# A change to a kernel

A Trainium2 kernel in raw Bass. Each change is traced through the code before it is run; then its result is given, and at the end why.

## The inputs

From the reference program:

~~~python
kernel_name = 'mk_metaformer_d4_conv_nchw256_r4_7f0809'
~~~

The reference program's inputs, by name, type and shape:

~~~text
x: float32 [8, 64, 32, 32]
L0_conv_w_qkv: float32 [768, 64]
L0_conv_w_out: float32 [64, 256]
L0_conv_b_out: float32 [64]
L0_ffn_Wg: float32 [64, 8]
L0_ffn_bg: float32 [8]
L0_ffn_W1: float32 [8, 64, 256]
L0_ffn_b1: float32 [8, 256]
L0_ffn_W2: float32 [8, 256, 64]
L0_ffn_b2: float32 [8, 64]
L1_conv_W: float32 [64, 64]
L1_conv_b: float32 [64]
L1_ffn_gate_w: float32 [64, 8]
L1_ffn_gate_b: float32 [8]
L1_ffn_W1: float32 [8, 64, 128]
L1_ffn_b1: float32 [8, 128]
L1_ffn_W2: float32 [8, 128, 64]
L1_ffn_b2: float32 [8, 64]
L2_conv_ln_w: float32 [64]
L2_conv_ln_b: float32 [64]
L2_conv_skip_scale: float32 [1]
L2_conv_proj_w: float32 [64, 64]
L2_conv_proj_b: float32 [64]
L2_conv_W_in: float32 [8, 66]
L2_conv_conv_w: float32 [48, 1, 3]
L2_conv_conv_b: float32 [48]
L2_conv_dt_bias: float32 [2]
L2_conv_A_log: float32 [2]
L2_conv_D: float32 [2]
L2_conv_rms_w: float32 [16]
L2_conv_W_out: float32 [16, 8]
L2_ffn_Wg: float32 [64, 8]
L2_ffn_bg: float32 [8]
L2_ffn_W1: float32 [8, 64, 256]
L2_ffn_b1: float32 [8, 256]
L2_ffn_W2: float32 [8, 256, 64]
L2_ffn_b2: float32 [8, 64]
L3_conv_w_reduce: float32 [64, 64]
L3_conv_w_span: float32 [9, 64]
L3_conv_gamma: float32 [64]
L3_conv_beta: float32 [64]
L3_ffn_Wr: float32 [64, 8]
L3_ffn_br: float32 [8]
L3_ffn_ln_g: float32 [8, 64]
L3_ffn_ln_b: float32 [8, 64]
L3_ffn_W1: float32 [8, 64, 256]
L3_ffn_b1: float32 [8, 256]
L3_ffn_W2: float32 [8, 256, 64]
L3_ffn_b2: float32 [8, 64]
~~~

## The kernel

This version passes the check below. Parts that the changes do not touch are left out, as marked.

~~~python
from contextlib import ExitStack
import numpy as np
import concourse.bass as bass
from concourse import mybir
FP32 = mybir.dt.float32
I32 = mybir.dt.int32
BF16 = mybir.dt.bfloat16
ALU = mybir.AluOpType
ACT = mybir.ActivationFunctionType
AX = mybir.AxisListType
B, C, S = 8, 64, 1024
R = 2
P = R * C
Q = B // R
# ... lines 15 to 21 left out
SPLIT, DM, DIN, DST, NH, HD = 8, 8, 16, 16, 2, 8
# ... lines 23 to 39 left out
HIDDEN = {"L0": 2, "L1": 1, "L2": 2, "L3": 2}
def columns():
    sizes = [("ident", P), ("center", P), ("mean64", P), ("ones64", P), ("mean16", P),
             ("pairs", P), ("heads", P), ("rank", E), ("eps5", 1), ("eps6", 1),
             ("l0_wkT", 256), ("l0_wvT", 256), ("l0_wq", 128), ("l0_woT", 128), ("l0_bo", 1),
             ("l1_wT", C), ("l1_b", C)]
    for name, blocks in HIDDEN.items():
        sizes += [(name + "_wg", R * E), (name + "_bg", E), (name + "_w1", E * blocks * 128),
                  (name + "_w2", E * blocks * C), (name + "_b1", E * blocks), (name + "_b2", E)]
# ... lines 49 to 71 left out
def build(nc, x_dram, w_dram, seg_dram, out_dram):
    ctx = ExitStack()
    with ctx:
# ... lines 75 to 80 left out
        X = sb("X", [P, Q * S])
        XN = sb("XN", [P, Q * S])
# ... lines 83 to 90 left out
        end_dram = nc.dram_tensor("scratch_end", (P, NCH), FP32, kind="Internal").ap()
        gate_dram = nc.dram_tensor("scratch_g", (len(HIDDEN), NT, R, E, T), FP32, kind="Internal").ap()
        PS = ctx.enter_context(nc.psum_tensor("PS", [P, 8, T], FP32))
        def w(name, lo=0, hi=None, rows=slice(None)):
            at, n = COLS[name]
            return W[rows, at + lo:at + (n if hi is None else hi)]
# ... lines 97 to 248 left out
        with nc.Block() as block:
            @block.sync
            def _(sp):
                xv = x_dram.rearrange("(q r) c s -> (r c) q s", r=R)
                for r in range(R):
                    src = x_dram.rearrange("(q r) c s -> r c q s", r=R)[r]
                    sp.dma_start(X[half(r), :].rearrange("c (q s) -> c q s", q=Q), src).then_inc(loaded.sem, 16)
# ... lines 256 to 268 left out
        def layer_norm(dst, src, eps, affine=None):
# ... lines 270 to 272 left out
            with nc.Block() as block:
                @block.tensor
                def _(pe):
                    with pe.Fori(0, NT // FLY) as i:
                        for k in range(FLY):
                            pe.wait_ge(ln_normed.sem, ln_normed.at(i * FLY + (k + 1 - FLY)))
                            nc.tensor.matmul(PS[:, k, :], w("center"), tile(src, i * FLY + k),
                                             start=True, stop=True).then_inc(ln_centered.sem, 1)
                        for k in range(FLY):
                            pe.wait_ge(ln_squared.sem, ln_squared.at(i * FLY + (k + 1)))
                            nc.tensor.matmul(PS[:, FLY + k, :], w("mean64"), SQ[:, k, :],
                                             start=True, stop=True).then_inc(ln_varied.sem, 1)
                @block.scalar
                def _(act):
                    act.preload_act_table_set(LN_EXP)
                    with act.Fori(0, NT // FLY) as i:
                        for k in range(FLY):
                            act.wait_ge(ln_centered.sem, ln_centered.at(i * FLY + (k + 1)))
                            nc.scalar.activation(SQ[:, k, :], PS[:, k, :], ACT.Square)\
                                .then_inc(ln_squared.sem, 1)
                        for k in range(FLY):
                            act.wait_ge(ln_varied.sem, ln_varied.at(i * FLY + (k + 1)))
                            nc.scalar.activation(LOG[:, k, :], PS[:, FLY + k, :], ACT.Ln, bias=w(eps))\
                                .then_inc(ln_log.sem, 1)
                        for k in range(FLY):
                            act.wait_ge(ln_log.sem, ln_log.at(i * FLY + (k + 1)))
                            nc.scalar.activation(INV[:, k, :], LOG[:, k, :], ACT.Exp, scale=-0.5)\
                                .then_inc(ln_inverted.sem, 1)
                @block.vector
                def _(dve):
                    with dve.Fori(0, NT // FLY) as i:
                        for k in range(FLY):
                            dve.wait_ge(ln_inverted.sem, ln_inverted.at(i * FLY + (k + 1)))
                            if affine is None:
                                nc.vector.tensor_tensor(tile(dst, i * FLY + k), PS[:, k, :], INV[:, k, :],
                                                        ALU.mult).then_inc(ln_normed.sem, 1)
                            else:
                                nc.vector.tensor_tensor(NRM[:, k, :], PS[:, k, :], INV[:, k, :],
                                                        ALU.mult).then_inc(ln_scaled.sem, 1)
                                dve.wait_ge(ln_scaled.sem, ln_scaled.at(i * FLY + (k + 1)))
                                nc.vector.tensor_scalar(tile(dst, i * FLY + k), NRM[:, k, :], w(affine[0]),
                                                        w(affine[1]), ALU.mult, ALU.add)\
                                    .then_inc(ln_normed.sem, 1)
            for c in (ln_centered, ln_squared, ln_varied, ln_log, ln_inverted, ln_normed):
                c.base += NT
            if affine:
                ln_scaled.base += NT
        def experts(layer, over_all=False, norms=1):
            blocks = HIDDEN[layer]
            NB = E * blocks
            NORMS = norms
            renorm = norms == 2
            G = T // TOK
            GR = G * R
            a = Arena()
            XS, H = a.take(2, T), a.take(4, R * T)
            XE = a.take(2, T) if renorm else XS
            WB, TMP, SUM = a.take(2, E, T), a.take(2, T), a.take(2, T)
            RT = a.take(2, T)
            gates = gate_dram[sorted(HIDDEN).index(layer)]
            SQ, CEN, VAR, INV, NEWT = (a.take(T) for _ in range(5))
            L, M, SC, S1, S2, GATE = (a.take(GR, E) for _ in range(6))
            EX, EY = a.take(GR, E + 1), a.take(GR, E + 1)
            M1, M2, W1, W2 = (a.take(GR) for _ in range(4))
            D = EX[:, :, E:E + 1].rearrange("p a b -> p (a b)")
            GATES = GATE.rearrange("p (g r) e -> p g (r e)", r=R)
            NEWTON = 2 + 3 * 3
            RANK, WEIGH = 11 + (2 if over_all else 1), 3 + (6 if over_all else 2)
            SIDE = 7
            NBAT = NB // 2
            if renorm:
                pe_at = {0: "center", 1: "vary", 3.5: "logits", 4: "center2", 5: "vary2", 6.5: "turn"}
                act_at = {0: "square", 4: "bend square2", 6.5: "rows"}
                dve_at = {-1: "keep", 0: "start 3", 1: "3 3 norm", 3: "rank", 4: "keep2 weigh start2 3",
                          5: "3 3 norm2"}
            elif norms == 1:
                pe_at = {0: "center", 1: "vary", 4.5: "logits", 6.5: "turn"}
                act_at = {0: "square", 5: "bend", 6.5: "rows"}
                dve_at = {-1: "keep", 0: "start 3", 1: "3", 2: "3 norm", 4: "rank", 5: "weigh"}
            else:
                pe_at = {0: "logits", 2.5: "turn"}
                act_at = {1: "bend", 2.5: "rows"}
                dve_at = {1: "rank", 3: "weigh"}
            def over(m):
                return m.unsqueeze(2).to_broadcast([P, GR, E])
            with nc.Block() as block:
                @block.sync
                def _(sp):
                    def spread(p):
                        k = p % 2
                        sp.wait_ge(g_rows.sem, g_rows.at(p + 1))
                        sp.dma_start(gates[p].rearrange("r e t -> (r e) t"), RT[0:GW, k, :])\
                            .then_inc(g_kept.sem, 16)
                        sp.wait_ge(g_kept.sem, g_kept.at((p + 1) * 16))
                        if p > 1:
                            sp.wait_ge(e_scaled.sem, e_scaled.at((p - 1) * E))
                        for lo, hi, done in ((0, EARLY, e_first[k]), (EARLY, E, e_rest[k])):
                            for r in range(R):
                                sp.dma_start(WB[half(r), k, lo:hi, :],
                                             gates[p, r:r + 1, lo:hi, :].to_broadcast([C, hi - lo, T]))\
                                    .then_inc(done.sem, 16)
                    def input_of(t):
                        if t > 1:
                            sp.wait_ge(e_hidden.sem, e_hidden.at((t - 1) * NB))
                        sp.dma_start(XS[:, t % 2, :], XN[:, t * T:(t + 1) * T]).then_inc(e_input[t % 2].sem, 16)
                    if not norms:
                        input_of(0)
                        input_of(1)
                    spread(0)
                    for t in range(NT - 1):
                        if not norms and t + 2 < NT:
                            input_of(t + 2)
                        spread(t + 1)
                @block.gpsimd
                def _(pool):
                    def tile_of(t, k):
                        for e in range(1, E):
                            pool.wait_ge(e_scaled.sem, e_scaled.at(t * E + (e + 1)))
                            if e > 1:
                                pool.wait_ge(e_added.sem, e_added.at(t * (E - 1) + (e - 1)))
                            nc.gpsimd.tensor_tensor(SUM[:, k, :], SUM[:, k, :], TMP[:, e % 2, :], ALU.add)\
                                .then_inc(e_added.sem, 1)
                    with pool.Fori(0, NT // 2) as i:
                        for k in range(2):
                            tile_of(i * 2 + k, k)
                @block.tensor
                def _(pe):
                    mm = nc.tensor.matmul
                    def center(p, k, n):
                        if n:
                            pe.wait_ge(g_taken.sem, g_taken.at(p + 1))
                        else:
                            pe.wait_ge(g_rows.sem, g_rows.at(p))
                        mm(PS[:, SIDE, :], w("center"), XS[:, k, :] if n else tile(X, p),
                           start=True, stop=True).then_inc(ln_centered.sem, 1)
                    def vary(p, k, n):
                        pe.wait_ge(ln_squared.sem, ln_squared.at(p * NORMS + (n + 1)))
                        mm(PS[:, SIDE, :], w("mean64"), SQ, start=True, stop=True).then_inc(ln_varied.sem, 1)
                    def logits(p, k, turn=None):
                        if norms:
                            pe.wait_ge(ln_normed.sem, ln_normed.at(p * NORMS + 1))
                        else:
                            pe.wait_ge(e_input[k].sem, e_input[k].at((turn + 1) * 16))
                            pe.wait_ge(g_rows.sem, g_rows.at(p))
                        for g in range(G):
                            last = mm(PS[:, SIDE, g * R * E:(g + 1) * R * E], XS[:, k, g * TOK:(g + 1) * TOK],
                                      w(layer + "_wg"), start=True, stop=True)
                        last.then_inc(g_logits.sem, 1)
                    def transpose(p, k):
                        if renorm:
                            pe.wait_ge(ln_taken.sem, ln_taken.at((p + 1) * (2 * NORMS)))
                        pe.wait_ge(g_split.sem, g_split.at(p + 1))
                        for g in range(G):
                            last = mm(PS[0:GW, SIDE, g * TOK:(g + 1) * TOK], GATES[:, g, :], w("ident"),
                                      start=True, stop=True)
                        last.then_inc(g_turned.sem, 1)
                    def prepare(what, p, k, turn):
                        if what == "center":
                            center(p, k, 0)
                        elif what == "vary":
                            vary(p, k, 0)
                        elif what == "logits":
                            logits(p, k, turn)
                        elif what == "center2":
                            center(p, k, 1)
                        elif what == "vary2":
                            vary(p, k, 1)
                        elif what == "turn":
                            transpose(p, k)
                    def up(t, k, b):
                        if norms and b == 0:
# ... lines 444 to 449 left out
                    def tile_of(t, k, i, more=True):
                        def down(b):
                            e, part = divmod(b, blocks)
# ... lines 453 to 455 left out
                            for r in range(R):
                                last = mm(PS[half(r), 4 + e % 2, :], w(layer + "_w2", b * C, (b + 1) * C),
                                          H[:, b % 4, r * T:(r + 1) * T], start=part == 0, stop=part == blocks - 1)
                            if part == blocks - 1:
                                last.then_inc(e_out.sem, 1)
                        for n in range(NBAT):
# ... lines 462 to 467 left out
                            if more:
                                prepare(pe_at.get(n), t + 1, 1 - k, i + k)
                            down(2 * n)
                            down(2 * n + 1)
                            if more:
                                prepare(pe_at.get(n + 0.5), t + 1, 1 - k, i + k)
                    for b in sorted(pe_at):
                        if pe_at[b] == "turn":
                            up(0, 0, 0)
                            up(0, 0, 1)
                        prepare(pe_at[b], 0, 0, 0)
# ... lines 479 to 484 left out
                def _(act):
# ... lines 486 to 490 left out
                    def bend(p):
# ... lines 492 to 496 left out
                    def rows(p, k, first):
# ... lines 498 to 501 left out
                    def prepare(steps, p, k, first=False):
                        for what in steps.split():
                            if what == "square":
                                square(p, 0)
                            elif what == "bend":
                                bend(p)
                            elif what == "square2":
                                square(p, 1)
                            elif what == "rows":
                                rows(p, k, first)
# ... lines 512 to 515 left out
                    def tile_of(t, k, more=True):
                        for n in range(NBAT):
                            if more:
                                prepare(act_at.get(n - 0.5, ""), t + 1, 1 - k)
# ... lines 520 to 525 left out
                            if more:
                                prepare(act_at.get(n, ""), t + 1, 1 - k)
                    for b in sorted(act_at):
                        if act_at[b] == "rows":
                            bend_up(0, 0)
                            bend_up(0, 1)
                        prepare(act_at[b], 0, 0, first=True)
# ... lines 533 to 538 left out
                def _(dve):
                    v = nc.vector
                    rank_of = w("rank").unsqueeze(1).to_broadcast([P, GR, E])
# ... lines 542 to 544 left out
                    def invert(p, k, n, chain, what):
                        step = chain.step
                        if what.startswith("start"):
                            dve.wait_ge(ln_varied.sem, ln_varied.at(p * NORMS + (n + 1)))
                            v.tensor_scalar(VAR, PS[:, SIDE, :], w("eps5"), None, ALU.add).then_inc(ln_taken.sem, 1)
# ... lines 550 to 562 left out
                    def rank(p):
# ... lines 564 to 570 left out
                        for src, m, sel in ((L, M1, S1), (M, M2, S2)):
                            step(v.tensor_reduce(m, src, AX.X, ALU.max))
                            step(v.tensor_tensor(SC, src, over(m), ALU.is_equal))
                            step(v.tensor_tensor(SC, SC, rank_of, ALU.mult))
                            step(v.tensor_reduce(W1, SC, AX.X, ALU.max))
# ... lines 576 to 583 left out
                    def weigh(p):
# ... lines 585 to 587 left out
                        if over_all:
# ... lines 589 to 591 left out
                            step(v.tensor_reduce(M1, EX[:, :, 0:E], AX.X, ALU.add))
# ... lines 593 to 602 left out
                    def prepare_all(p, k):
                        chains = [Chain(dve, ln_newton, p * (NORMS * NEWTON) + n * NEWTON) for n in range(NORMS)]
                        norm = [0]
                        def run(steps):
                            for what in steps.split():
                                if what in ("keep", "keep2"):
                                    keep(p, int(what == "keep2"))
                                elif what == "rank":
                                    rank(p)
                                elif what == "weigh":
                                    weigh(p)
# ... lines 614 to 618 left out
                    def tile_of(t, k, i, more=True):
                        prepare = prepare_all(t + 1, 1 - k)
                        if more:
                            prepare(dve_at.get(-1, ""))
                        for e in range(E):
# ... lines 624 to 633 left out
                            if more:
                                prepare(dve_at.get(e, ""))
                        dve.wait_ge(e_added.sem, e_added.at((t + 1) * (E - 1)))
                        v.tensor_tensor(tile(X, t), tile(X, t), SUM[:, k, :], ALU.add).then_inc(e_fold.sem, 1)
                    prepare = prepare_all(0, 0)
                    for e in sorted(dve_at):
                        prepare(dve_at[e])
# ... lines 641 to 645 left out
            if not norms:
# ... lines 647 to 664 left out
        def linear_attention():
# ... lines 666 to 672 left out
            with nc.Block() as block:
                @block.sync
                def _(sp):
                    for k in range(2):
                        sp.dma_start(XIN[:, k, :], XN[:, k * S:(k + 1) * S]).then_inc(a_input[k].sem, 16)
                    with sp.Fori(0, Q // 2 - 1) as i:
                        for k in range(2):
                            sp.wait_ge(a_out.sem, a_out.at((i * 2 + k + 1) * 2))
                            sp.dma_start(XIN[:, k, :], XN[:, bass.ds(i * (2 * S) + (k + 2) * S, S)])\
# ... lines 682 to 684 left out
                def _(pe):
# ... lines 686 to 693 left out
                    def pair(q, k, i, more=True):
                        XS = XIN[:, k, :]
                        def turn(u):
# ... lines 697 to 707 left out
                        turn(0)
                        k_of(q, k, 2)
                        turn(1)
                        k_of(q, k, 3)
                        turn(2)
                        turn(3)
# ... lines 714 to 775 left out
                def _(dve):
                    v = nc.vector
                    def pair(q, more=True):
                        def maximum(u, q=q):
                            dve.wait_ge(a_k.sem, a_k.at(q * NU + (u + 1)))
                            v.tensor_reduce(NM[:, u:u + 1], wide(2 * (u % 2)), AX.X, ALU.max, negate=True)\
# ... lines 782 to 812 left out
                        for h in range(2):
                            dve.wait_ge(a_out.sem, a_out.at(q * 2 + (h + 1)))
                            xt = X[:, bass.ds(q * S + h * T, T)]
                            v.scalar_tensor_tensor(xt, PS[:, 4 + h, :], w("l0_bo"), xt, ALU.add, ALU.add)\
                                .then_inc(a_done.sem, 1)
                    for u in range(2):
                        dve.wait_ge(a_k.sem, a_k.at(u + 1))
                        v.tensor_reduce(NM[:, u:u + 1], wide(2 * u), AX.X, ALU.max, negate=True)\
# ... lines 821 to 824 left out
        def similarity():
# ... lines 826 to 833 left out
            pe_at = {1: "mapped", 3: "norm"}
            act_at = {1: "square", 5: "root"}
            dve_at = {2: "shift", 4: "guard", 6: "unit"}
# ... lines 837 to 845 left out
            with nc.Block() as block:
                @block.sync
                def _(sp):
                    for k in range(2):
                        sp.dma_start(XS[:, k, :], XN[:, k * S:(k + 1) * S]).then_inc(s_input[k].sem, 16)
                    with sp.Fori(0, Q // 2 - 1) as i:
                        for k in range(2):
                            sp.wait_ge(s_unit.sem, s_unit.at(i * 2 + (k + 1)))
                            sp.dma_start(XS[:, k, :], XN[:, bass.ds(i * (2 * S) + (k + 2) * S, S)])\
                                .then_inc(s_input[k].sem, 16)
                @block.tensor
                def _(pe):
                    mm = nc.tensor.matmul
                    def prepare(what, q, k, turn):
                        if what == "mapped":
                            pe.wait_ge(s_input[k].sem, s_input[k].at((turn + 1) * 16))
                            pe.wait_ge(s_chain.sem, s_chain.at(q))
                            for r in range(R):
                                for m in range(JS):
                                    last = mm(PS[:, 4 + r, m * C:(m + 1) * C],
                                              XS[half(r), k, m * TOK:(m + 1) * TOK],
                                              w("l1_wT", rows=half(r)), start=True, stop=True)
# ... lines 868 to 899 left out
                    pairs(pe, body, prepare, pe_at)
                @block.scalar
                def _(act):
                    act.preload_act_table_set(LN_EXP)
                    def prepare(what, q, k, turn):
                        if what == "square":
                            act.wait_ge(s_input[k].sem, s_input[k].at((turn + 1) * 16))
# ... lines 907 to 920 left out
                    pairs(act, body, prepare, act_at)
                @block.vector
                def _(dve):
                    v = nc.vector
                    def prepare(what, q, k, turn):
# ... lines 926 to 938 left out
                    def body(q, k, beside):
# ... lines 940 to 947 left out
                        for h in range(2):
                            xt = X[:, bass.ds(q * S + h * T, T)]
                            v.tensor_tensor(xt, PS[:, 6 + h, :], xt, ALU.add).then_inc(s_done.sem, 1)
                    pairs(dve, body, prepare, dve_at)
        TM = T
        def mamba_project():
# ... lines 954 to 968 left out
            with nc.Block() as block:
# ... lines 970 to 987 left out
                def _(pool):
# ... lines 989 to 995 left out
                    for r in range(R):
                        step(nc.gpsimd.tensor_copy(WIN[half(r), r, :], w("m_win", rows=half(r))))
                @block.tensor
                def _(pe):
                    mm = nc.tensor.matmul
                    for q in range(Q):
                        for h in range(2):
                            last = mm(PS[:, 4 + h, :], w("m_wdt", q * P, (q + 1) * P),
                                      XN[:, q * S + h * T:q * S + (h + 1) * T], start=q == 0, stop=q == Q - 1)
# ... lines 1005 to 1007 left out
                    with pe.Fori(0, Q) as q:
                        for u, (r, k) in enumerate(UNITS):
                            pe.wait_ge(m_raw.sem, m_raw.at(q * NU + (u - 3)))
                            for h in range(2):
                                last = mm(PS[:, 2 * (u % 4) + h, :], WIN[:, r, k * P:(k + 1) * P],
                                          XN[:, bass.ds(q * S + h * T, T)], start=True, stop=True)
# ... lines 1014 to 1108 left out
        def mamba_scan():
# ... lines 1110 to 1128 left out
            QUADS = [slice(g * CHUNK, (g + 1) * CHUNK) for g in range(SQ4)]
# ... lines 1130 to 1133 left out
            with nc.Block() as block:
                @block.sync
                def _(sp):
                    def constants():
                        for k in range(2):
                            for rows in (slice(0, SEG_DYN),):
                                sp.dma_start(MOVE[rows, k, :, :],
                                             seg_dram[rows, 0:UNITS4 * S].rearrange("r (u s) -> r u s", u=UNITS4))\
                                    .then_inc(c_const.sem, 16)
                            for rows in (slice(0, SEG_AT), slice(SEG_DYN, SEG_K)):
                                sp.dma_start(FIXED[rows, k, :, :],
                                             seg_dram[rows, UNITS4 * S:].rearrange("r (n m) -> r n m", m=P))\
                                    .then_inc(c_const.sem, 16)
                    def ends():
                        for g in range(SQ4):
                            for s2 in range(2):
                                rows = end_dram[QUADS[g], :].rearrange("(b s h) j -> s b h j", b=B, h=NH)[s2]
                                lo = g * CHUNK + s2 * DST
                                sp.dma_start(ENDS[lo:lo + DST, :, :, :],
                                             rows.unsqueeze(0).to_broadcast([DST, B, NH, NCH]))\
# ... lines 1154 to 1217 left out
                def _(pool):
                    def weigh(b):
# ... lines 1220 to 1237 left out
                    weigh(0)
                    pool.wait_ge(c_ends.sem, c_ends.at(SQ4 * 2 * 16))
                    spread(0)
                    for b in range(B):
                        if b + 1 < B:
                            weigh(b + 1)
# ... lines 1244 to 1249 left out
                def _(act):
# ... lines 1251 to 1272 left out
                    def bend(b, n):
# ... lines 1274 to 1289 left out
                    bend(0, 0)
                    carried(0)
                    for b in range(B):
                        for n in range(NB):
                            if n + 1 < NB:
                                bend(b, n + 1)
                            elif b + 1 < B:
                                bend(b + 1, 0)
# ... lines 1298 to 1455 left out
        def mamba_gate():
# ... lines 1457 to 1459 left out
            with nc.Block() as block:
# ... lines 1461 to 1498 left out
                def _(act):
                    act.preload_act_table_set(LN_EXP)
                    with act.Fori(0, Q) as q:
# ... lines 1502 to 1504 left out
                        for r in range(R):
# ... lines 1506 to 1508 left out
                            step(nc.scalar.activation(ROOT[:, r, :],
                                                      PS[:, 2 * r:2 * r + 2, :].rearrange("p a b -> p (a b)"),
                                                      ACT.Ln, bias=w("eps5")))
                            step(nc.scalar.activation(ROOT[:, r, :], ROOT[:, r, :], ACT.Exp, scale=-0.5))
                @block.vector
                def _(dve):
# ... lines 1515 to 1521 left out
                    def pair(q, more=True):
# ... lines 1523 to 1533 left out
                        for h in range(2):
                            xt = XN[:, bass.ds(q * S + h * T, T)]
# ... lines 1536 to 1541 left out
        def mamba_output():
            FLY = 4
            with nc.Block() as block:
                @block.tensor
                def _(pe):
                    with pe.Fori(0, NT // FLY) as i:
                        for k in range(FLY):
                            t = i * FLY + k
                            pe.wait_ge(p_done.sem, p_done.at(t + 1 - FLY))
                            nc.tensor.matmul(PS[:, k, :], w("m_proj"), tile(XN, t), start=True, stop=True)\
                                .then_inc(p_out.sem, 1)
                @block.vector
                def _(dve):
                    with dve.Fori(0, NT // FLY) as i:
                        for k in range(FLY):
                            t = i * FLY + k
                            dve.wait_ge(p_out.sem, p_out.at(t + 1))
                            nc.vector.scalar_tensor_tensor(tile(X, t), PS[:, k, :], w("m_projb"), tile(X, t),
                                                           ALU.add, ALU.add).then_inc(p_done.sem, 1)
        def involution():
# ... lines 1562 to 1567 left out
            with nc.Block() as block:
                @block.tensor
                def _(pe):
                    mm = nc.tensor.matmul
                    for t in range(NT):
                        last = mm(PS[:, t, :], w("i_wr"), XN[:, t * T:(t + 1) * T], start=True, stop=True)
# ... lines 1574 to 1578 left out
                def _(act):
# ... lines 1580 to 1586 left out
                    f(SD, PS[:, 0, 0:1], ACT.Sqrt, bias=w("eps5")).then_inc(b_total.sem, 1)
# ... lines 1588 to 1590 left out
                def _(dve):
# ... lines 1592 to 1596 left out
                    step(v.reciprocal(SD, SD))
                    step(v.tensor_scalar(VAR, PS[:, 0, 0:1], w("eps5"), None, ALU.add))
                    step(v.tensor_tensor(SCALE, SD, SD, ALU.mult))
                    step(v.scalar_tensor_tensor(SCALE, SCALE, -0.5, VAR, ALU.mult, ALU.mult))
                    step(v.scalar_tensor_tensor(SD, SCALE, 1.5, SD, ALU.add, ALU.mult))
                    step(v.tensor_tensor(SCALE, SD, w("i_gamma"), ALU.mult))
                    step(v.tensor_tensor(SHIFT, NEGM, SCALE, ALU.mult))
                    step(v.tensor_tensor(SHIFT, SHIFT, w("i_beta"), ALU.add))
                @block.gpsimd
                def _(pool):
                    nc.gpsimd.memset(XP, 0.0).then_inc(b_cleared.sem, 1)
            OWN = (2, 4, 7)
            NADD = WIN3 - len(OWN) - 1
            with nc.Block() as block:
                @block.sync
                def _(sp):
                    def load(q, k):
                        sp.dma_start(XP[:, k, 1:1 + IMG, 1:1 + IMG],
                                     XN[:, bass.ds(q * S, S)].rearrange("p (a b) -> p a b", b=IMG))\
                            .then_inc(i_input[k].sem, 16)
                    for k in range(2):
                        load(k, k)
                    with sp.Fori(0, Q // 2 - 1) as i:
                        for k in range(2):
                            sp.wait_ge(i_scaled.sem, i_scaled.at((i * 2 + (k + 1)) * (2 * WIN3)))
                            load(i * 2 + (k + 2), k)
                @block.tensor
                def _(pe):
                    with pe.Fori(0, Q) as q:
                        for h in range(2):
                            for tap in range(WIN3):
                                n = h * WIN3 + tap
                                pe.wait_ge(i_scaled.sem, i_scaled.at(q * (2 * WIN3) + (n - 3)))
                                nc.tensor.matmul(PS[:, n % 6, :], w("i_ws", tap * P, (tap + 1) * P),
                                                 RN[:, bass.ds(q * S + h * T, T)], start=True, stop=True)\
                                    .then_inc(i_kern.sem, 1)
                @block.vector
                def _(dve):
                    v = nc.vector
                    with dve.Fori(0, Q // 2) as i:
                        for k in range(2):
                            q = i * 2 + k
                            dve.wait_ge(i_input[k].sem, i_input[k].at((i + 1) * 16))
                            for h in range(2):
                                xt = X[:, bass.ds(q * S + h * T, T)]
                                own, others = Chain(dve, i_own, q * 6 + h * 3), 0
                                for tap in range(WIN3):
                                    n = h * WIN3 + tap
                                    dve.wait_ge(i_kern.sem, i_kern.at(q * (2 * WIN3) + (n + 1)))
                                    if tap in OWN:
                                        dst = OSUM if tap == OWN[0] else OTMP
                                    elif others == 0:
                                        dst, others = SUM[:, h, :], 1
                                    else:
                                        m = h * NADD + others - 1
                                        dve.wait_ge(i_added.sem, i_added.at(q * (2 * NADD) + (m - 3)))
                                        dst, others = TMP[:, others - 1, :], others + 1
                                    dy, dx = divmod(tap, 3)
                                    v.tensor_tensor(dst.rearrange("p (a b) -> p a b", b=IMG),
                                                    XP[:, k, h * ROWS_T + dy:h * ROWS_T + dy + ROWS_T, dx:dx + IMG],
                                                    PS[:, n % 6, :].rearrange("p (a b) -> p a b", b=IMG), ALU.mult)\
                                        .then_inc(i_scaled.sem, 1)
                                    if tap in OWN[1:]:
                                        dve.wait_ge(i_scaled.sem, i_scaled.at(q * (2 * WIN3) + (n + 1)))
                                        own.step(v.tensor_tensor(OSUM, OSUM, OTMP, ALU.add))
                                own.step(v.scalar_tensor_tensor(xt, OSUM, 2.0, xt, ALU.mult, ALU.add))
                                dve.wait_ge(i_added.sem, i_added.at(q * (2 * NADD) + (h + 1) * NADD))
                                v.scalar_tensor_tensor(xt, SUM[:, h, :], 2.0, xt, ALU.mult, ALU.add)\
                                    .then_inc(i_done.sem, 1)
                @block.gpsimd
                def _(pool):
                    mine = [tap for tap in range(WIN3) if tap not in OWN]
                    with pool.Fori(0, Q) as q:
                        for h in range(2):
                            for j, tap in enumerate(mine[1:]):
                                m = h * NADD + j
                                pool.wait_ge(i_scaled.sem, i_scaled.at(q * (2 * WIN3) + (h * WIN3 + tap + 1)))
                                if j:
                                    pool.wait_ge(i_added.sem, i_added.at(q * (2 * NADD) + m))
                                nc.gpsimd.tensor_tensor(SUM[:, h, :], SUM[:, h, :], TMP[:, j, :], ALU.add)\
# ... lines 1677 to 1683 stand in the diff
        experts("L1", over_all=True, norms=0)
        layer_norm(XN, X, "eps6")
        layer_norm(XN, XN, "eps5", ("m_lnw", "m_lnb"))
        mamba_project()
        mamba_scan()
# ... lines 1689 to 1695 stand in the diff
        with nc.Block() as block:
            @block.sync
            def _(sp):
                for r in range(R):
                    dst = out_dram.rearrange("(q r) c s -> r c q s", r=R)[r]
                    sp.dma_start(dst, X[half(r), :].rearrange("c (q s) -> c q s", q=Q))\
                        .then_inc(loaded.sem, 16)
                sp.wait_ge(loaded.sem, loaded.at(32))
def packed(inputs):
    import numpy as _np
    f = {k: _np.asarray(v) for k, v in inputs.items()}
    W = _np.zeros((P, NCOLS), _np.float32)
    def put(name, a, rows=slice(None)):
        at, n = COLS[name]
        W[rows, at:at + n] = a.reshape(a.shape[0], n)
    p = _np.arange(P)
    eye = _np.eye(P, dtype=_np.float32)
    same = (p[:, None] // C == p[None, :] // C).astype(_np.float32)
    put("ident", eye)
    put("center", eye - same / C)
    put("mean64", same / C)
    put("ones64", same)
    put("mean16", (p[:, None] // DIN == p[None, :] // DIN).astype(_np.float32) / DIN)
    put("pairs", (p[:, None] % C == p[None, :] % C).astype(_np.float32) / (B * S))
    put("heads", (p[:, None] // 32 == p[None, :] // 32).astype(_np.float32))
    put("rank", _np.tile(_np.arange(E, 0, -1, dtype=_np.float32), (P, 1)))
    put("eps5", _np.full((P, 1), 1e-5, _np.float32))
    put("eps6", _np.full((P, 1), 1e-6, _np.float32))
    def both(a):
        return _np.concatenate([a] * R)
    def diagonal(a, n):
        out = _np.zeros((n, a.shape[0], n, a.shape[1]), _np.float32)
        for i in range(n):
            out[i, :, i] = a
        return out.reshape(n * a.shape[0], n * a.shape[1])
    qkv = f["L0_conv_w_qkv"]
    put("l0_wkT", both(qkv[256:512].T))
    put("l0_wvT", both(qkv[512:768].T))
    put("l0_wq", qkv[0:256].reshape(2, P, C).transpose(1, 0, 2))
    put("l0_woT", f["L0_conv_w_out"].T.reshape(2, P, C).transpose(1, 0, 2))
    put("l0_bo", both(f["L0_conv_b_out"][:, None]))
    put("l1_wT", both(f["L1_conv_W"].T))
    put("l1_b", _np.tile(f["L1_conv_b"], (P, 1)))
    gates = {"L0": ("Wg", "bg"), "L1": ("gate_w", "gate_b"), "L2": ("Wg", "bg"), "L3": ("Wr", "br")}
    for name, blocks in HIDDEN.items():
        g = {k: f[f"{name}_ffn_{k}"] for k in gates[name] + ("W1", "b1", "W2", "b2")}
        put(name + "_wg", diagonal(g[gates[name][0]], R))
        put(name + "_bg", _np.tile(g[gates[name][1]], (P, 1)))
        put(name + "_w1", both(g["W1"].transpose(1, 0, 2)))
        put(name + "_b1", g["b1"].reshape(E * blocks, 128).T)
        put(name + "_w2", g["W2"].reshape(E * blocks, 128, C).transpose(1, 0, 2))
        put(name + "_b2", both(g["b2"].T))
    m = {k[8:]: v for k, v in f.items() if k.startswith("L2_conv_")}
    put("m_lnw", both(m["ln_w"][:, None]))
    put("m_lnb", both(m["ln_b"][:, None]))
    win = _np.stack([diagonal(m["W_in"][:, k * DIN:(k + 1) * DIN], SPLIT) for k in range(4)], 1)
    put("m_win", both(win))
    put("m_cw", _np.tile(m["conv_w"].reshape(3, DIN, TAPS).transpose(1, 0, 2).reshape(DIN, -1), (SPLIT, 1)))
    put("m_cb", _np.tile(m["conv_b"].reshape(3, DIN).T, (SPLIT, 1)))
    wdt = _np.zeros((R, SPLIT, DM, Q, SPLIT // 2, B, 2, NH), _np.float32)
    for q in range(Q):
        for r in range(R):
            for s in range(SPLIT):
                wdt[r, s, :, q, s // 2, q * R + r, s % 2] = m["W_in"][:, 4 * DIN:]
    put("m_wdt", wdt.reshape(P, Q * P))
    put("m_dtb", _np.tile(m["dt_bias"][:, None], (P // NH, 1)))
    put("m_alog", _np.tile(m["A_log"][:, None], (P // NH, 1)))
    put("m_dh", _np.tile(_np.repeat(m["D"], HD)[:, None], (SPLIT, 1)))
    put("m_own", (p[:, None] // DST % 2 == _np.arange(2)).astype(_np.float32))
    put("m_rms", _np.tile(m["rms_w"][:, None], (SPLIT, 1)))
    put("m_wout", diagonal(m["W_out"], SPLIT))
    put("m_skip", _np.tile(m["skip_scale"][:, None], (P, 1)))
    put("m_proj", diagonal(m["proj_w"], R))
    put("m_projb", both(m["proj_b"][:, None]))
    put("i_wr", diagonal(f["L3_conv_w_reduce"].T, R))
    put("i_ws", _np.stack([diagonal(_np.repeat(f["L3_conv_w_span"][k][:, None], C, 1), R)
                           for k in range(WIN3)], 1))
    put("i_gamma", both(f["L3_conv_gamma"][:, None]))
    put("i_beta", both(f["L3_conv_beta"][:, None]))
    put("l3_g", both(f["L3_ffn_ln_g"].T))
# ... lines 1776 to 1809 left out
~~~

## The check

Each version is built for the chip and then run in the instruction-level simulator with its race detector on. The run must end, and the outputs must be finite and agree with the reference within bounds. A version can fail by a data race, a semaphore race, a deadlock, NaN or inf, wrong values, a read of memory that it has not written, or a refusal by the build. The simulator fills memory that was never written with NaN and refuses most reads of bytes that still belong to an earlier tile.

## Change 1, to the kernel above

~~~diff
--- before.py
+++ after.py
@@ -1677,7 +1677,8 @@
                                     .then_inc(i_added.sem, 1)
         layer_norm(XN, X, "eps6")
         linear_attention()
-        experts("L0")
+        layer_norm(XN, X, "eps5")
+        experts("L0", norms=0)
         layer_norm(XN, X, "eps6")
         similarity()
         layer_norm(XN, X, "eps5")
@@ -1689,7 +1690,8 @@
         mamba_gate()
         layer_norm(XN, XN, "eps5", ("m_lnw", "m_lnb"))
         mamba_output()
-        experts("L2")
+        layer_norm(XN, X, "eps5")
+        experts("L2", norms=0)
         layer_norm(XN, X, "eps6")
         involution()
         experts("L3", norms=2)
~~~

### Trace

1. Hunk 1 replaces `experts("L0")` (default `norms=1`) by `layer_norm(XN, X, "eps5")` followed by `experts("L0", norms=0)`. It touches XN, SQ/LOG/INV, PS banks in the `ln_*` counters, then XS through `e_input`, bank SIDE=7 and the `g_*` and `e_*` counters. Hunk 2 does the same for L2 after `mamba_output()`. No tile shape changes; what moves is the schedule table chosen inside `experts`.

2. Who writes XN before the new reads? `input_of` copies `XN[:, t * T:(t + 1) * T]` to XS. The added `layer_norm(XN, X, "eps5")` writes `tile(dst, i * FLY + k)` for all NT tiles through `ln_normed`, in its own Block before the experts Block. X is complete from `linear_attention` or `mamba_output`. For L2, XN was an input of `m_proj` matmuls, but each `p_done` follows its `p_out`, so those reads are over. The data are right in name and order.

3. Do the layer_norm counters balance? Each call increments `ln_centered` through `ln_normed` NT times and adds `c.base += NT`; with affine None `ln_scaled` is untouched. They balance. For `norms=0` the base updates stand after `if not norms:`, in lines left out; nothing rests on them below.

4. Which schedule do L0 and L2 now take? With `norms=0`: `pe_at = {0: "logits", 2.5: "turn"}`, `act_at = {1: "bend", 2.5: "rows"}`, `dve_at = {1: "rank", 3: "weigh"}`. The keys of PE and ACT count batches n in `range(NBAT)`; the keys of DVE count experts e in `range(E)`. `NB = E * blocks` and `NBAT = NB // 2`, and HIDDEN gives L1 blocks=1 but L0 and L2 blocks=2. So a batch is two experts for L1 and one expert for L0 and L2. Does the table still line up?

5. How large is E? The `norms=1` table has `6.5: "turn"` under `pe_at.get(n + 0.5)`, which must fire for the passing L0, so NBAT with blocks=2 is at least 7; NBAT = E there, so E is at least 7, and any such value serves.

6. L1 by hand, tile t=0. At n=0 PE prepares logits, then `down(0)`, `down(1)`; `divmod(b, 1)` gives experts 0 and 1. After n=2, experts 0 to 5 have their `e_out` increments. Then turn: `pe.wait_ge(g_split.sem, g_split.at(p + 1))`. DVE reaches weigh after e=3, which needs expert 3 only; that output is already issued. The wait can be met, so L1 runs.

7. L0 by hand, tile t=0. `divmod(b, 2)` in `down` gives e = b // 2. At n=0, `down(0)`, `down(1)` finish expert 0 (`part == blocks - 1` increments `e_out`). n=1 finishes expert 1, n=2 finishes expert 2. Then `prepare(pe_at.get(2.5), 1, ...)` calls `transpose(1, k)`, which waits for `g_split.at(2)`, the split gates of tile 1. `down(6)` and `down(7)`, expert 3, come only at n=3, behind that wait in the PE stream.

8. Who raises `g_split` for tile 1? The gates come from DVE's `weigh`, called by `prepare(dve_at.get(e, ""))` at e=3, after the expert-3 work in the loop body (lines 624 to 633 left out). The `e_out`/`e_scaled` counters and the two output banks `4 + e % 2` show that this body consumes each expert's PSUM output as e advances. DVE at e=3 therefore needs the fourth `e_out`, which PE has not issued. PE waits for weigh of tile 1; weigh waits behind expert 3; expert 3 waits behind PE's turn. That is a cycle.

9. Does the prologue escape or feed this? It runs `prepare(dve_at[e])` for tile 0 with no expert loop between, so tile 0 obtains its gates and the first steady tile starts. The only spare `g_split` is tile 0's, consumed by its own turn. Could the old table have the same cycle? It has weigh at e=5 and turn at 6.5, after expert 6, so that order closes correctly for blocks=2.

10. The L2 hunk repeats the cycle, but is never reached. Weighing: buffers and normalization look sound; the stall in the first `experts("L0", norms=0)` tile occurs on every schedule, resting on the hidden DVE body consuming expert e before `prepare(e)`. The forecast is a deadlock.

Verdict before the run: it deadlocks (chance of passing: 5 in 100).

### Result

The version deadlocked.

~~~text
DeadlockException: Deadlock detected!
simulate(): machine quiescent with 21 timeline(s) still parked — deadlock:
  Core 0: PE waits for DVE, DVE waits for PE.
  The program has branches, so an instruction said to be still to come may never run.
  Core 0: PE is stuck at I-1484 (Matmult, kernel.py:426): g_split (Sem117) is 5 and must be >= 6. DVE I-2391 (EventSemaphore, just before kernel.py:630) would add 1, but comes 12 instructions after I-2367, where DVE is stuck; 14 more instructions would add to it.
  Core 0: DVE is stuck at I-2367 (RegisterAlu, just before kernel.py:630): e_out (Sem129) is 7 and must be >= 8. PE I-1442 (Matmult, kernel.py:457) adds 1 on each pass of its loop, and PE is stuck in that loop at I-1484; 127 more instructions would add to it.
  Core 0: SP is stuck at I-1201 (DMACopy, kernel.py:377): e_hidden (Sem122) is 12 and must be >= 20. PE I-1412 (Matmult, kernel.py:447) adds 1 on each pass of its loop, and PE is stuck in that loop at I-1484; 221 more instructions would add to it.
  Core 0: PL is stuck at I-1295 (RegisterAlu, just before kernel.py:393): e_scaled (Sem130) is 7 and must be >= 8. DVE I-2289 (TensorScalarPtr, k
~~~

## Trying a fix

Steps 7 and 8 found it. PE's `g_split` wait (5, needs 6) is `transpose` at key 2.5, from `experts("L0", norms=0)`; DVE's `e_out` wait (7, needs 8) is expert 3. With `blocks` 2 the turn must follow batch 3, so PE and ACT keys become 4.5.

~~~diff
--- before.py
+++ after.py
@@ -351,6 +351,7 @@
                 dve_at = {-1: "keep", 0: "start 3", 1: "3", 2: "3 norm", 4: "rank", 5: "weigh"}
             else:
-                pe_at = {0: "logits", 2.5: "turn"}
-                act_at = {1: "bend", 2.5: "rows"}
+                turn_at = 2.5 if blocks == 1 else 4.5
+                pe_at = {0: "logits", turn_at: "turn"}
+                act_at = {1: "bend", turn_at: "rows"}
                 dve_at = {1: "rank", 3: "weigh"}
             def over(m):
~~~

For L0 and L2, batch 3 now issues expert 3 before PE waits for `g_split`, so DVE can reach `weigh`; ACT takes the rows before batch 5, after that same turn. L1 keeps 2.5. No count or tile changes. The remaining risk is in left-out ACT and counter lines, or in top-two choices shifted by the Ln and Exp normalization. Both seem small against the cycle removed. Chance of passing: 86 in 100.

The patched version passed the check.

The run confirms that key 4.5 lets L0 and L2 finish, with values within bounds; the patched version was not run on a chip. The patch cures the fault and keeps both hunks of the change. By the printed loops a `turn` key of 3.5 would also follow expert 3; that key was not run. "ACT takes the rows before batch 5" guesses at left-out lines: the printed lines place `rows` at the start of ACT's pass n = 5.

## Why change 1 failed

A `turn` key must fall after the batch that finishes the last expert DVE consumes before `weigh`. The rule comes from the printed loops: PE and ACT look their keys up by batch n, DVE by expert e, and `NBAT = NB // 2` makes the ratio depend on `blocks`.

Before the change, L0 and L2 were protected by their own table, with `weigh` at 5 and `turn` at 6.5, and L1 by `blocks` being 1. A chip would hang too: the Trainium skill's hang page names unsatisfiable semaphore waits as a cause.

The trace in hindsight. Steps 7 and 8 decided it, and both hold.

Step 8 rested on the left-out DVE body consuming expert e before `prepare(dve_at.get(e, ""))`. The message settles that: DVE is parked on `e_out`, with a `g_split` increment 12 instructions further on. Step 5's bound of at least 7 is consistent with E = 8: SP's wait in `input_of(2)` is `e_hidden.at(NB)`, reported as 20, which gives NB = 16 with `blocks` 2. Step 9's claim that only tile 0's `g_split` is available agrees with a count of 5; both readings take a counter start of 4, which is inferred.

That the stalled call is L0's is likely; the message does not name the layer. Step 10's L2 cycle was not reached in the failing run. The patched version ran through both layers, and no second fault appeared behind the first.

To carry over. When a layer is moved to another schedule table, convert every engine's keys to one unit using that layer's own `blocks`, then check that each wait falls after the work its producer still needs.
